# A change to a kernel

A Trainium2 kernel in raw Bass. Each change is traced through the code before it is run; then its result is given, and at the end why.

## The inputs

From the reference program:

~~~python
kernel_name = 'mk_gnn_ffn_d4_gnn_r32_3b1894'
~~~

The reference program's inputs, by name, type and shape:

~~~text
x: float32 [256, 768]
src: int32 [8192]
dst: int32 [8192]
edge_type_34: int32 [8192]
L0_gnn_W1: float32 [768, 6144]
L0_gnn_a_src1: float32 [8, 768]
L0_gnn_a_dst1: float32 [8, 768]
L0_gnn_b1: float32 [6144]
L0_gnn_W2: float32 [6144, 768]
L0_gnn_a_src2: float32 [1, 768]
L0_gnn_a_dst2: float32 [1, 768]
L0_gnn_b2: float32 [768]
L0_ffn_fc1_w: float32 [96, 768]
L0_ffn_fc1_b: float32 [96]
L0_ffn_fc2_w: float32 [768, 96]
L0_ffn_fc2_b: float32 [768]
L0_ffn_gate_pair: float32 [6, 2, 768]
L0_ffn_atom_in_w: float32 [5, 96, 768]
L0_ffn_atom_in_b: float32 [5, 96]
L0_ffn_atom_out_w: float32 [5, 768, 96]
L0_ffn_atom_out_b: float32 [5, 768]
L0_ffn_balance_bias: float32 [6, 2]
L1_gnn_W1: float32 [768, 6144]
L1_gnn_a_src1: float32 [8, 768]
L1_gnn_a_dst1: float32 [8, 768]
L1_gnn_b1: float32 [6144]
L1_gnn_W2: float32 [6144, 768]
L1_gnn_a_src2: float32 [1, 768]
L1_gnn_a_dst2: float32 [1, 768]
L1_gnn_b2: float32 [768]
L1_ffn_W1: float32 [512, 768]
L1_ffn_b1: float32 [512]
L1_ffn_W2: float32 [768, 512]
L1_ffn_b2: float32 [768]
L1_ffn_Wo: float32 [768, 768]
L1_ffn_bo: float32 [768]
L1_ffn_gamma: float32 [768]
L1_ffn_beta: float32 [768]
L2_gnn_W: float32 [768, 768]
L2_gnn_b: float32 [768]
L2_ffn_router_w: float32 [768, 8]
L2_ffn_router_b: float32 [8]
L2_ffn_w1: float32 [8, 768, 64]
L2_ffn_w2: float32 [8, 768, 64]
L2_ffn_w3: float32 [8, 64, 768]
L3_gnn_W_rel: float32 [34, 768, 768]
L3_gnn_W_root: float32 [768, 768]
L3_gnn_b_rgcn: float32 [768]
L3_gnn_W_gcn: float32 [768, 768]
L3_gnn_b_gcn: float32 [768]
L3_ffn_Wr: float32 [768, 8]
L3_ffn_br: float32 [8]
L3_ffn_W1: float32 [8, 768, 96]
L3_ffn_b1: float32 [8, 96]
L3_ffn_W2: float32 [8, 96, 768]
L3_ffn_b2: float32 [8, 768]
L3_ffn_ln_g: float32 [768]
L3_ffn_ln_b: float32 [768]
~~~

## The kernel

This version passes the check below. Parts that the changes do not touch are left out, as marked.

~~~python
from contextlib import ExitStack, contextmanager
import numpy as np
import concourse.bass as bass
from concourse import mybir
FP32 = mybir.dt.float32
BF16 = mybir.dt.bfloat16
FP32R = mybir.dt.float32r
INT32 = mybir.dt.int32
UINT32 = mybir.dt.uint32
ALU = mybir.AluOpType
ACT = mybir.ActivationFunctionType
AX = mybir.AxisListType
P = 128
N = 256
M = N // P
D = 768
K = D // P
# ... lines 18 to 22 left out
REL = 34
HALF = D // 2
# ... lines 25 to 30 left out
NCLS, ATOMS, FH = 6, 5, 96
INNER = 512
EXP2, HID2 = 8, 64
EXP3, HID3 = 8, 96
# ... lines 35 to 43 left out
        before = self.n
# ... lines 45 to 49 left out
def gnn_ffn_kernel(nc, t):
    ctx = ExitStack()
    with ctx:
# ... lines 53 to 59 left out
        x_sb = sb("x_sb", [P, M, D])
        xT_hi = sb("xT_hi", [P, K, N], FP32R)
        xT_lo = sb("xT_lo", [P, K, N], FP32R)
# ... lines 63 to 67 left out
        h_sb = z_b[:, :, :].rearrange("p (m a) n -> p m (a n)", m=M)
# ... lines 69 to 73 left out
        ge = spare[:, 0:M * EXP3 * (HID3 + 1)].rearrange("p (m e h) -> p m e h", m=M, e=EXP3)
        a_bc = sb("a_bc", [P, 2, D])
        gamma_bc, beta_bc = a_bc[:, 0, :], a_bc[:, 1, :]
# ... lines 77 to 116 left out
        stats = sb("stats", [P, M, 2, 6])
        mv = sb("mv", [P, M, 2])
        std = sb("std", [P, M])
        rstd = sb("rstd", [P, M])
# ... lines 121 to 128 left out
        rw_hi = sb("rw_hi", [P, K * 8], FP32R)
        rw_lo = sb("rw_lo", [P, K * 8], FP32R)
        rb = sb("rb", [P, 8])
        lg = sb("lg", [P, 16, M, 8])
# ... lines 133 to 149 left out
        bank = [ctx.enter_context(nc.psum_tensor(f"bank{i}", [P, 512], FP32)) for i in range(8)]
# ... lines 151 to 157 left out
        w_used = sem("w_used")
# ... lines 159 to 172 left out
        ln_var, ln_std, ln_xn, ln_t, ln_high, ln_low = [sem("ln_" + s) for s in ("var", "std", "xn", "t", "high", "low")]
# ... lines 174 to 178 left out
        sum_mm, att2_mm, out_ready = sem("sum_mm"), sem("att2_mm"), sem("out_ready")
        f_mm = [sem(f"ffn{s}_mm") for s in range(4)]
        f_act = [sem(f"ffn{s}_act") for s in range(4)]
        f_dve = [sem(f"ffn{s}_dve") for s in range(4)]
        atoms_kept, atoms_t = sem("atoms_kept"), sem("atoms_t")
        g_mm, g_kept, g_high, g_low, g_out = [sem("gcn_" + s) for s in ("mm", "kept", "high", "low", "out")]
        rw_high, rw_low = sem("rw_high"), sem("rw_low")
        r_count, r_mm, r_high, r_low, r_out, r_acc = [sem("rel_" + s) for s in ("count", "mm", "high", "low", "out", "acc")]
# ... lines 187 to 189 left out
        stored = sem("stored")
        C_GAT, C_FFN0, C_FFN1, C_GCN2, C_FFN2, C_ROOT, C_REL, C_GCN3, C_FFN3 = (0, 20), 18, 38, 41, 42, 45, 46, 81, 82
        def nth(c):
            return c - 1 if c < C_GAT[1] else c - 3
        NTH_GAT = (0, 18)
        def half_of(c):
            return (c + 1) % 2 if c in (C_FFN0, C_FFN0 + 1) else c % 2
        SHAPES = {C_FFN0: (P, (3, 3), (ATOMS + 1) * FH), C_FFN0 + 1: (FH + 1, (3, 3), D), C_FFN1: (P, (3, 3), INNER),
                  C_FFN1 + 1: (P, (3, 1), D), C_FFN2: (P, (3, 3), INNER), C_FFN2 + 1: (P, (3, 3), INNER),
                  C_FFN2 + 2: (P, (3, 1), D), C_FFN3 + 1: (HID3 + 1, (3, 3), D), C_FFN3 + 2: (HID3 + 1, (1, 1), D)}
        WHOLE = (P, (3, 3), D)
        def used(c):
            return c + 3
# ... lines 203 to 206 left out
        def flat(ap):
            return ap.rearrange("p a b -> p (a b)")
        NODE_BANKS = [[(3, 0, 512, 0), (5, 0, 256, 512)], [(6, 0, 512, 0), (7, 0, 256, 512)]]
        SUM_BANKS = [[(0, 0, 512, 0), (2, 0, 256, 512)], [(1, 0, 512, 0), (2, 256, 512, 512)]]
        TURNED = [((2, 3), (1, 4)), ((0, 1), (4, 2)), ((0, 1), (2, 4)), ((0, 1), (2, 4)), ((0, 1), (2, 4)), ((2, 4), (6, 7)),
                  ((0, 1), (4, 3)), ((4, 7), (1, 6)), ((2, 4), (6, 7))]
        AGG_BANKS = [[(3, 0, 512, 0), (5, 0, 256, 512)], [(0, 0, 512, 0), (1, 0, 256, 512)]]
        def turned_half(buf, m, half):
            return buf[:, 3 * half:3 * half + 3, m * P:(m + 1) * P]
        def turned_bank(i, m, half):
            return bank[TURNED[i][m][half]][:, 0:3 * P].rearrange("p (k n) -> p k n", k=3)
        SUMMED = [(0, SUM_BANKS[0][1]), (1, SUM_BANKS[1][1]), (0, SUM_BANKS[0][0]), (1, SUM_BANKS[1][0])]
        HT3 = [[flat(ap[0:HID3 + 1, 2 * j:2 * j + 2, :]) for ap in (hid_hi, hid_lo)] for j in range(3)] + \
              [[ap[0:HID3 + 1, 0, 0:512] for ap in (h_hi, h_lo)]]
        ZT = [flat(ap[0:FH + 1, 2:6, :])[:, 0:ATOMS * P] for ap in (hid_hi, hid_lo)]
        REL_C = [aT_hi, aT_lo]
        REL_BANKS = [[(0, 0, 512, 0), (2, 0, 256, 512)], [(1, 0, 512, 0), (6, 0, 256, 512)]]
        REL_T = [(hid_hi, hid_lo), (xT_hi, xT_lo)]
        block = ctx.enter_context(nc.Block())
        @block.sync
        def _(sp):
            sp.dma_start(x_sb[:, :, :], row_tiles(t["x"], P)).then_inc(ld_x, 16)
            for j, name in enumerate(("src", "dst", "edge_type_34")):
                sp.dma_start(edge_i[:, j, :], t[name]).then_inc(ld_edge, 16)
            def load(n, dram, shape=WHOLE):
                rows_, tiles, cols = shape
                even = rows_ - rows_ % 16
                for p in range(2):
                    part = row_tiles(dram, rows_)[:, p * tiles[0]:p * tiles[0] + tiles[p], :]
                    sp.wait_ge(w_high[p], n)
                    sp.wait_ge(w_low[p], n)
                    sp.dma_start(w_in[0:even, p, 0:tiles[p], 0:cols], part[0:even]).then_inc(w_full[p], 16)
                    if even < rows_:
                        sp.dma_start(w_in[even:rows_, p, 0:tiles[p], 0:cols], part[even:rows_]).then_inc(w_row[p], 16)
            def load_chunk(c, dram):
                load(nth(c), dram, SHAPES.get(c, WHOLE))
            def gat(layer):
                w1, w2, n0 = t[f"L{layer}_gnn_W1"], t[f"L{layer}_gnn_W2"], NTH_GAT[layer]
                load(n0 + 1, w1[:, 0:D])
                if layer == 0:
                    sp.wait_ge(zeroed, 1)
                    sp.dma_start(table.rearrange("(p t) n -> p t n", p=P),
                                 zrow[:, :].unsqueeze(1).to_broadcast([P, ROWS // P, N])).then_inc(cleared, 16)
                with sp.Fori(0, HEADS - 1) as h:
# ... lines 251 to 262 left out
            load_chunk(C_FFN2 + 1, t["L2_ffn_w2"])
            load_chunk(C_FFN2 + 2, t["L2_ffn_w3"])
            load_chunk(C_ROOT, t["L3_gnn_W_root"])
            with sp.Fori(0, REL) as r:
                load(r + nth(C_REL), t["L3_gnn_W_rel"][bass.ds(r * D, D), :])
            load_chunk(C_GCN3, t["L3_gnn_W_gcn"])
# ... lines 269 to 278 stand in the diff
            pool.memset(zrow[:, :], 0.0).then_inc(zeroed, 1)
            pool.memset(ones[:, :], 1.0).then_inc(consts, 1)
            pool.memset(zero[:, :], 0.0).then_inc(consts, 1)
            pool.memset(hat[:, :], 1.0).then_inc(w_used, 2)
            pool.memset(first[:, :], 0.0).then_inc(b_taken, 1)
# ... lines 284 to 331 left out
            for p in range(2):
# ... lines 333 to 338 left out
                if p == 0:
                    pool.wait_ge(e_added, 16 * ET + 16)
                    pool.wait_ge(r_count, REL - 1)
# ... lines 342 to 346 left out
        def _(pe):
            def mm(out, lhsT, rhs, start=True, stop=True, **kw):
                return pe.matmul(out, lhsT, rhs, start=start, stop=stop, **kw)
            def mm3(outs, lhsT, start, stop, **kw):
                for a in range(2):
                    for out, rhs in outs:
                        for b in range(2 - a):
                            last = mm(out, lhsT[a], rhs[b], start and a + b == 0, stop and a == 1, **kw)
                return last
            def part(hi, lo, *idx):
                return hi[idx], lo[idx]
# ... lines 358 to 360 left out
            def chunk(c):
                weights(nth(c))
# ... lines 363 to 366 left out
            def idle(b, n):
                for _ in range(n):
                    mm(bank[b][:, :], zero[:, 0:P], zero[:, :])
# ... lines 370 to 377 left out
            def of_tile(i, m):
                def ready(k):
                    if m == 0 and k % 3 == 0:
                        pe.wait_ge(ln_low, 4 * i + k // 3 + 1)
                    if m == 1 and k == 0:
                        pe.wait_ge(ln_low, 4 * i + 4)
                    if m == 0 and k == 4 and i > 0:
                        turn_tile(i, 1)
                return ready
            def of_both(i):
                def ready(k):
                    if k % 3 == 0:
                        pe.wait_ge(ln_low, 4 * i + 3 + k // 3)
                return ready
            def pair(mark, before, k):
                if k % 2 == 0:
                    pe.wait_ge(mark, before + k // 2 + 1)
            def nodes(m, banks, lhs, rhs, ready=lambda k: None):
                n = len(lhs)
                for k in range(n):
                    ready(k)
                    last = mm3([(bank[b][:, c0:c1], rhs(k, o, o + c1 - c0)) for (b, c0, c1, o) in banks[m]],
                               lhs[k], k == 0, k == n - 1)
                return last
            def node_tile(hi, lo, m, ks):
                return [(hi[:, k, m * P:(m + 1) * P], lo[:, k, m * P:(m + 1) * P]) for k in range(ks)]
            def of_w(half, rows_=P):
                return lambda k, c0, c1: (w_hi[0:rows_, half, k, c0:c1], w_lo[0:rows_, half, k, c0:c1])
# ... lines 406 to 421 left out
            def gat(layer, between=lambda: None):
                c0, n0, b0 = C_GAT[layer], NTH_GAT[layer], layer * HEADS
                def up(h, n, first=False):
                    for m, banks in ((0, (5, 6)), (1, (3, 4))):
# ... lines 426 to 437 left out
                        last.then_inc(*((h_mm, 1) if m == 0 else (w_used, 2 if first else 1)))
                def down(h, n, i0, i1):
# ... lines 440 to 448 left out
                    if i1 == M * K:
                        last.then_inc(w_used, 1)
                def down_last(h, n):
# ... lines 452 to 454 left out
                    for j in range(3):
# ... lines 456 to 458 left out
                        for m, (b, c0_, c1, o) in SUMMED:
# ... lines 460 to 465 left out
                            if b == 1:
                                last.then_inc(w_used, 2)
# ... lines 468 to 510 left out
            def count():
                pe.wait_ge(ln_low, 4)
# ... lines 513 to 534 left out
            for k in range(K):
                if k % 3 == 0:
                    pe.wait_ge(ln_low, 4 + k // 3 + 1)
                last = mm3([(bank[3][0:NCLS, 0:ATOMS * FH], of_w(1)(k, FH, (ATOMS + 1) * FH))],
                           part(xT_hi, xT_lo, slice(0, P), k, slice(0, NCLS)), k == 0, k == K - 1)
            last.then_inc(f_mm[0], 1)
# ... lines 541 to 544 left out
            last.then_inc(w_used, 1)
# ... lines 546 to 553 left out
            pe.wait_ge(f_dve[0], 3)
            mm(bank[5][0:FH + 1, 0:2 * NCLS], ones[0:NCLS, 0:FH + 1], flat(wdiag[:, :, :])).then_inc(f_mm[0], 1)
            idle(0, 19)
            pe.wait_ge(f_dve[0], 7)
            chunk(C_FFN0 + 1)
            hid0 = [part(hid_hi, hid_lo, slice(0, FH + 1), 0, slice(m * P, (m + 1) * P)) for m in range(M)]
            nodes(0, NODE_BANKS, [hid0[0]] + [(ZT[0][:, d * P:(d + 1) * P], ZT[1][:, d * P:(d + 1) * P]) for d in range(ATOMS)],
                  of_w(0, FH + 1)).then_inc(f_mm[0], 1)
            pe.wait_ge(e_cntT_low, 1)
            nodes(1, NODE_BANKS, [hid0[1]], of_w(0, FH + 1)).then_inc(w_used, 1)
# ... lines 564 to 578 left out
            chunk(C_FFN1)
            columns(INNER // P, 0, xT_hi, xT_lo, K, 3, (f_mm[1], w_used), of_both(3))
            chunk(C_FFN1 + 1)
            columns(K, 1, hid_hi, hid_lo, INNER // P, 5, (f_mm[1], f_mm[1], w_used), lambda k: pair(f_dve[1], 0, k))
            chunk(C_FFN1 + 2)
            nodes(0, NODE_BANKS, node_tile(xT_hi, xT_lo, 0, K), of_w(0), lambda k: pair(f_dve[1], 2, k)).then_inc(f_mm[1], 1)
            nodes(1, NODE_BANKS, node_tile(xT_hi, xT_lo, 1, K), of_w(0)).then_inc(w_used, 1)
            def gcn(s, half, c, i, n):
                turn_tile(i, 0, n)
                idle(TURNED[i][1][0], 2)
                chunk(c)
                nodes(0, NODE_BANKS, node_tile(xT_hi, xT_lo, 0, K), of_w(half), of_tile(i, 0)).then_inc(g_mm, 1)
                nodes(1, NODE_BANKS, node_tile(xT_hi, xT_lo, 1, K), of_w(half), of_tile(i, 1)).then_inc(w_used, 1)
                pe.wait_ge(e_cntT_low, 1)
                for sm in range(M):
                    idle(AGG_BANKS[1][0][0], 0 if sm else 2)
                    pe.wait_ge(g_low, 2 * s + sm + 1)
                    for m in range(M):
                        last = mm3([(bank[b][:, c0:c1], of_h(sm, o, o + c1 - c0)) for (b, c0, c1, o) in AGG_BANKS[m]],
                                   part(cntT_hi, cntT_lo, slice(0, P), sm, slice(m * P, (m + 1) * P)), sm == 0, sm == M - 1,
# ... lines 599 to 611 stand in the diff
            def gated(m, half, ready):
                for k in range(K):
                    ready(k)
                    last = mm3([(bank[((3, 5), (4, 7))[m][half]][:, :], of_w(half)(k, 0, INNER))],
# ... lines 616 to 624 stand in the diff
            pe.wait_ge(x_many, 1)
            mm(bank[1][:, 0:2], ones[:, :], many[:, 0:2]).then_inc(x_type, 1)
            for m in range(M):
                idle(2, 4 if m else 0)
                pe.wait_ge(f_dve[2], 2 + m)
                for j in range(2):
                    for k in (2 * j, 2 * j + 1):
                        last = pe.transpose(bank[3 + j][:, (k % 2) * N + m * P:(k % 2) * N + (m + 1) * P],
                                            flat(neg_b[:, 2 * m:2 * m + 2, :])[:, k * P:(k + 1) * P], ident[:, :])
                    if m == 1:
                        last.then_inc(f_mm[2], 1)
            chunk(C_FFN2 + 2)
            nodes(0, NODE_BANKS, node_tile(hid_hi, hid_lo, 0, INNER // P), of_w(0), lambda k: pair(f_dve[2], 3, k)).then_inc(f_mm[2], 1)
            nodes(1, NODE_BANKS, node_tile(hid_hi, hid_lo, 1, INNER // P), of_w(0)).then_inc(w_used, 1)
            pe.wait_ge(x_rows, 1)
            turn_tile(6, 0, 3)
            idle(4, 2)
            def product(m, lhs, half, ready=lambda k: None):
                for k in range(K):
                    ready(k)
                    last = mm3([(bank[b][:, c0:c1], of_w(half)(k, o, o + c1 - c0)) for (b, c0, c1, o) in REL_BANKS[m]],
# ... lines 646 to 648 left out
            product(0, node_tile(xT_hi, xT_lo, 0, K), 1, of_tile(6, 0)).then_inc(r_out, 1)
            product(1, node_tile(xT_hi, xT_lo, 1, K), 1, of_tile(6, 1)).then_inc(w_used, 1)
# ... lines 651 to 659 left out
            def excess():
                pe.wait_ge(r_count, REL + 1)
# ... lines 662 to 668 left out
            def relation(r, half, following):
                pe.wait_ge(r_low, r * 3 + 3)
                weights(r + nth(C_REL))
                pe.wait_ge(r_acc, r * 2 + 1)
                product(0, node_tile(*REL_T[half], 0, K), half).then_inc(r_out, 1)
                following()
                pe.wait_ge(r_acc, r * 2 + 2)
                product(1, node_tile(*REL_T[half], 1, K), half).then_inc(w_used, 1)
            pe.wait_ge(x_low, 1)
            mean(0, 0)
            idle(7, 7)
            with pe.Fori(0, REL // 2 - 1) as i:
                relation(i * 2, 0, lambda: mean(i * 2 + 1, 1))
                relation(i * 2 + 1, 1, lambda: mean(i * 2 + 2, 0))
            relation(REL - 2, 0, lambda: mean(REL - 1, 1))
            relation(REL - 1, 1, excess)
            pe.wait_ge(r_low, REL * 3 + 3)
            weights(REL + nth(C_REL))
            pe.wait_ge(r_acc, REL * 2 + 1)
            product(0, node_tile(*REL_T[0], 0, K), 0).then_inc(w_used, 1)
            gcn(1, 1, C_GCN3, 7, 2)
# ... lines 690 to 714 stand in the diff
            act.dma_start(b1c[:, 0, :], t["L0_gnn_b1"]).then_inc(ld_const, 16)
            act.dma_start(b1c[:, 1, :], t["L1_gnn_b1"]).then_inc(ld_const, 16)
            act.dma_start(bb[:, :], t["L0_ffn_balance_bias"]).then_inc(ld_const, 16)
            act.dma_start(sbias[0:FH, 0:ATOMS + 1], t["ffn0_bias"]).then_inc(ld_const, 16)
            act.dma_start(sbias[:, 6:10], t["L1_ffn_b1"]).then_inc(ld_const, 16)
            act.dma_start(sbias[:, 10:16], t["L1_ffn_b2"]).then_inc(ld_const, 16)
            def row_bc(out, dram, mark):
                act.dma_start(out, dram.partition_broadcast(P)).then_inc(mark, 16)
            def load_heads(layer, h):
                for j, a in enumerate(("a_src1", "a_dst1")):
                    row_bc(a_bc[:, j, :], t[f"L{layer}_gnn_{a}"][bass.ds(h, 1), :].rearrange("a n -> (a n)"), ld_a)
            def load_key(b):
                act.wait_ge(b_same, b)
                act.dma_start(flat(key_row[:, :, :]), key_rows[bass.ds(b, 1), :].rearrange("a n -> (a n)").partition_broadcast(P)).then_inc(ld_key, 16)
            def load_last(layer):
                for j, a in enumerate(("a_src2", "a_dst2")):
                    row_bc(a_bc[:, j, :], t[f"L{layer}_gnn_{a}"][0, :], ld_a)
            def keep(out, ps, mark, func=ACT.Copy, **kw):
                act.activation(out, ps, func, **kw).then_inc(mark, 1)
            odd_rows = [0, 0]
            def high(n, free, half, shape=WHOLE, parts=(0, 1), loaded=None):
                rows_, tiles, cols = shape
                act.wait_ge(w_used, free)
                for p in parts:
                    act.wait_ge(w_full[p], (n if loaded is None else loaded) * 16)
                    if rows_ % 16:
# ... lines 741 to 748 stand in the diff
                    deviations[0] += 1
                    act.wait_ge(ln_var, deviations[0])
                    keep(std[:, m:m + 1], mv[:, m, 1:2], ln_std, ACT.Sqrt, bias=LN_EPS)
            def evict_tile(i, m):
                for half in range(2):
                    act.wait_ge(ln_t, 4 * i + 2 * m + half + 1)
                    keep(turned_half(xT_hi, m, half), turned_bank(i, m, half), ln_high)
            def tile_by_tile(i):
                for m in range(M):
                    deviation(m)
                    evict_tile(i, m)
            def attend(u, ahead):
                act.wait_ge(masked, u + 1)
                for m in range(M):
                    keep(prob[:, m, :], leaky[:, m, :], exped, ACT.Exp, bias=small[:, m:m + 1])
                ahead()
                act.wait_ge(aT_mm, u + 1)
                keep(flat(aT_hi[:, :, :]), bank[7][:, :], aT_high)
            def gat(layer, after):
                c0, n0, b0 = C_GAT[layer], NTH_GAT[layer], layer * HEADS
                def head(h, ahead, first_head=False, last_head=False):
                    u = h + 9 * layer
                    for m, banks in ((0, (5, 6)), (1, (3, 4))):
                        if m == 0:
                            act.wait_ge(h_mm, h + (HEADS * layer + 1))
                        else:
                            act.wait_ge(w_used, h * 2 + used(c0))
# ... lines 776 to 782 left out
                    def kept(j):
                        act.wait_ge(att_mm, a + (j + 1))
                        for k in (2 * j, 2 * j + 1):
                            last = act.activation(z_b[:, k, :], bank[(5, 3, 4)[j]][:, (k % 2) * N:(k % 2 + 1) * N], ACT.Identity,
                                                  bias=b1_head[:, k:k + 1])
# ... lines 788 to 820 left out
                for i, (m, (b, c0_, c1, o)) in enumerate(SUMMED):
                    act.wait_ge(*((w_used, used(c0 + 17)) if b == 1 else (sum_mm, 2 * layer + max(i, 1))))
# ... lines 823 to 836 left out
            act.dma_start(flat(key_row[:, :, :]), key_rows[0, :].partition_broadcast(P)).then_inc(ld_key, 16)
# ... lines 838 to 844 left out
            act.wait_ge(f_mm[0], 1)
# ... lines 846 to 848 left out
            act.wait_ge(f_dve[0], 1)
            keep(gate[:, 8:11], gate[:, 0:3], f_act[0], ACT.Sqrt)
            act.wait_ge(f_dve[0], 2)
            keep(gate[:, 24:25], gate[:, 22:23], f_act[0], ACT.Tanh, scale=0.5)
            act.wait_ge(w_used, used(C_FFN0))
            keep(hrow[0:FH, :], bank[4][0:FH, 0:N], f_act[0], ACT.Gelu, bias=sbias[0:FH, 0:1])
            act.wait_ge(atoms_t, 1)
            for a in range(ATOMS):
                keep(hat[0:FH, a * NCLS:(a + 1) * NCLS], bank[2][0:FH, a * NCLS:(a + 1) * NCLS], f_act[0], ACT.Gelu,
                     bias=sbias[0:FH, a + 1:a + 2])
            act.wait_ge(f_dve[0], 4)
            keep(hid_hi[0:FH + 1, 0, :], hrow, f_act[0])
            act.wait_ge(f_dve[0], 6)
# ... lines 862 to 872 left out
            for c in range(INNER // P):
                act.wait_ge(*((f_mm[1], 1) if c < 2 else (w_used, used(C_FFN1))))
                for out in (z_b, hid_hi):
                    keep(out[:, c, :], bank[3 + c // 2][:, (c % 2) * N:(c % 2 + 1) * N], f_act[1], ACT.Relu,
                         bias=sbias[:, 6 + c:7 + c])
            high_chunk(C_FFN1 + 2)
            for c in range(K):
                act.wait_ge(*((f_mm[1], 2 + c // 2) if c < 4 else (w_used, used(C_FFN1 + 1))))
                for out in (neg_b, xT_hi):
                    keep(out[:, c, :], bank[5 + c // 2][:, (c % 2) * N:(c % 2 + 1) * N], f_act[1], ACT.Identity,
                         bias=sbias[:, 10 + c:11 + c])
            high_chunk(C_GCN2)
            def gcn(s, c):
                act.wait_ge(e_dinv, 1)
                for m in range(M):
                    act.wait_ge(*((g_mm, s + 1) if m == 0 else (w_used, used(c))))
# ... lines 889 to 904 left out
            act.wait_ge(f_dve[2], 1)
            keep(lg[:, 2, :, :], lg[:, 1, :, :], f_act[2], ACT.Exp)
            act.wait_ge(w_used, used(C_FFN2))
# ... lines 908 to 910 left out
            for j in range(2):
                act.wait_ge(f_mm[2], 3 + j)
# ... lines 913 to 920 left out
            for m in range(M):
                act.wait_ge(*((f_mm[2], 5) if m == 0 else (w_used, used(C_FFN2 + 2))))
# ... lines 923 to 930 left out
            def round_means(r, half, more):
# ... lines 932 to 935 left out
                for j in range(3):
                    act.wait_ge(r_mm, r * 3 + (j + 1))
                    keep(flat(REL_T[half][0][:, 2 * j:2 * j + 2, :]), bank[3 + j][:, :], r_high)
            with act.Fori(0, REL // 2 - 1) as i:
                for half in range(2):
                    round_means(i * 2 + half, half, True)
            for r in (REL - 2, REL - 1):
                round_means(r, r % 2, False)
            for p in range(2):
                act.wait_ge(w_gathered[p], 48)
                high(REL + nth(C_REL), REL + used(C_REL - 2), 0, parts=(p,), loaded=REL + nth(C_REL) - 1)
            for j in range(3):
                act.wait_ge(r_mm, REL * 3 + (j + 1))
                keep(REL_T[0][0][:, 2 * j:2 * j + 2, 0:P], bank[3 + j][:, 0:N].rearrange("p (k n) -> p k n", k=2), r_high)
            high_chunk(C_GCN3)
            evict_tile(7, 0)
            evict_tile(7, 1)
            act.dma_start(rw[:, :].rearrange("p (k e) -> p k e", k=K), row_tiles(t["L3_ffn_Wr"], P)).then_inc(ld_mid, 16)
            row_bc(rb[:, :], t["L3_ffn_br"], ld_mid)
            row_bc(hbias_bc[:, :], t["L3_ffn_b1"], ld_mid)
            row_bc(gamma_bc[:, :], t["L3_ffn_ln_g"], ld_mid)
            row_bc(beta_bc[:, :], t["L3_ffn_ln_b"], ld_mid)
            high_chunk(C_FFN3)
# ... lines 959 to 970 stand in the diff
                keep(HT3[j][0], bank[3 + j][0:HID3 + 1, :], f_act[3])
            deviation(0, 1)
        @block.vector
        def _(dve):
            step = Steps(dve, dve_step)
            add_, mul, mx = ALU.add, ALU.mult, ALU.max
            def tt(out, a, b, op):
                return dve.tensor_tensor(out, a, b, op)
            def ts(out, a, s1, op0, s2=None, op1=None):
                return dve.tensor_scalar(out, a, s1, s2, op0, op1) if op1 is not None else dve.tensor_scalar(out, a, s1, None, op0)
            def dot(out, a, b, acc, op0=mul, op1=add_):
                return dve.tensor_tensor_reduce(out=out, in0=a, in1=b, scale=1.0, scalar=0.0, op0=op0, op1=op1, accum_out=acc)
            def low_of(out, whole, high_, mark):
                tt(out, whole, high_.bitcast(FP32), ALU.subtract).then_inc(mark, 1)
            def low(n, half, shape=WHOLE, parts=(0, 1)):
                rows_, tiles, cols = shape
                for p in parts:
                    dve.wait_ge(w_high[p], n + 1)
                    low_of(w_lo[0:rows_, half, 3 * p:3 * p + tiles[p], 0:cols], w_in[0:rows_, p, 0:tiles[p], 0:cols],
                           w_hi[0:rows_, half, 3 * p:3 * p + tiles[p], 0:cols], w_low[p])
            def low_chunk(c, parts=(0, 1)):
                low(nth(c), half_of(c), SHAPES.get(c, WHOLE), parts)
            moments_taken = [0]
            def moments(buf, m):
                for j in range(2):
                    last = dve.bn_stats(stats[:, m, j, :], buf[:, m, j * HALF:(j + 1) * HALF])
                step(last)
                dve.bn_aggr(mv[:, m, :], flat(stats[:, m, :, :])).then_inc(ln_var, 1)
                moments_taken[0] += 1
                dve.wait_ge(ln_std, moments_taken[0])
                step(dve.reciprocal(rstd[:, m:m + 1], std[:, m:m + 1]))
            def stats_of(m):
                for j in range(2):
                    last = dve.bn_stats(stats[:, m, j, :], x_sb[:, m, j * HALF:(j + 1) * HALF])
                step(last)
                dve.bn_aggr(mv[:, m, :], flat(stats[:, m, :, :])).then_inc(ln_var, 1)
                moments_taken[0] += 1
            def scaled(m, before=0):
                dve.wait_ge(ln_std, moments_taken[0] - before)
                step(dve.reciprocal(rstd[:, m:m + 1], std[:, m:m + 1]))
                ts(xn[:, m, :], x_sb[:, m, :], mv[:, m, 0:1], ALU.subtract, rstd[:, m:m + 1], mul).then_inc(ln_xn, 1)
            def low_tile(i, m):
                for half in range(2):
                    dve.wait_ge(ln_high, 4 * i + 2 * m + half + 1)
                    low_of(turned_half(xT_lo, m, half), turned_bank(i, m, half), turned_half(xT_hi, m, half), ln_low)
            def biased(bias):
                dve.wait_ge(ld_bias, 16 * (bias + 1))
# ... lines 1018 to 1024 stand in the diff
                scaled(0)
                stats_of(1)
# ... lines 1027 to 1032 stand in the diff
            def scores(u, layer, ahead, together=False):
                dve.wait_ge(ld_a, u * 32 + 32)
                def h_parts(m):
                    dve.wait_ge(h_high, u * 4 + (m + 3 if together else 2 * m + 2))
                    low_of(h_lo[:, m, :], h_sb[:, m, :], h_hi[:, m, :], h_low)
                for j, m in ((0, 0), (1, 0), (0, 1), (1, 1)):
                    dve.wait_ge(h_kept, u * 4 + (m + 3 if together else 2 * m + 2))
                    last = dot(junk[:, :], h_sb[:, m, :], a_bc[:, j, :], scal[:, 2 * j + m:2 * j + m + 1])
# ... lines 1041 to 1047 left out
                for m in range(M):
                    last = dve.scalar_tensor_tensor(score[:, m, :], bank[7][:, 0:N], scal[:, 2 + m:3 + m], mask[:, m, :], add_, add_)
                step(last)
                step(dve.scalar_tensor_tensor(flat(leaky[:, :, :]), flat(score[:, :, :]), 0.2, flat(score[:, :, :]), mul, mx))
# ... lines 1052 to 1077 left out
            def gat(layer):
                c0, n0 = C_GAT[layer], NTH_GAT[layer]
                step(ts(flat(mask[:, :, :]), flat(cnt[:, layer, :, :]), 0.0, ALU.is_equal, NONE, mul))
                def head(h, first_head=False, last_head=False):
# ... lines 1082 to 1086 left out
                    def negative(j):
                        dve.wait_ge(z_kept, a + (j + 1))
                        ts(flat(neg_b[:, 2 * j:2 * j + 2, :]), flat(z_b[:, 2 * j:2 * j + 2, :]), 0.0, ALU.min).then_inc(z_neg, 1)
                    def unit(j):
                        dve.wait_ge(z_exp, a + (j + 1))
                        dve.scalar_tensor_tensor(flat(neg_b[:, 2 * j:2 * j + 2, :]), flat(neg_b[:, 2 * j:2 * j + 2, :]), -1.0,
                                                 flat(z_b[:, 2 * j:2 * j + 2, :]), add_, mx).then_inc(elu, 1)
# ... lines 1094 to 1122 left out
                def stream(m):
# ... lines 1124 to 1143 left out
            dve.scalar_tensor_tensor(key[:, :], key[:, :], float(N), edge_f[:, 1, :], mul, add_).then_inc(key_made, 1)
# ... lines 1145 to 1176 left out
            dve.tensor_reduce(deg[:, :], cnt[:, 0, :, :], AX.X, add_).then_inc(e_deg, 1)
# ... lines 1178 to 1184 left out
            last.then_inc(f_dve[0], 1)
            dve.wait_ge(f_act[0], 1)
# ... lines 1187 to 1191 left out
            tt(gate[:, 22:23], gate[:, 20:21], gate[:, 21:22], ALU.subtract).then_inc(f_dve[0], 1)
            step(tt(gate[:, 30:31], gate[:, 20:21], gate[:, 21:22], ALU.is_ge))
            ts(gate[:, 31:32], gate[:, 30:31], -1.0, mul, 1.0, add_)
            dve.wait_ge(f_act[0], 2)
# ... lines 1196 to 1201 left out
            last.then_inc(f_dve[0], 1)
            step(dve.memset(hrow[FH:FH + 1, :], 1.0))
            low_chunk(C_FFN0 + 1, parts=(1,))
            dve.wait_ge(f_act[0], 3)
            dve.memset(hrow[:, 0:NCLS], 0.0).then_inc(f_dve[0], 1)
            dve.wait_ge(e_std, 1)
            dve.reciprocal(dinv[:, :], sd[:, :]).then_inc(e_dinv, 1)
            dve.wait_ge(f_act[0], 4 + ATOMS)
            low_of(hid_lo[0:FH + 1, 0, :], hrow, hid_hi[0:FH + 1, 0, :], f_dve[0])
            dve.wait_ge(f_mm[0], 2)
# ... lines 1212 to 1216 left out
            last.then_inc(f_dve[0], 1)
            dve.wait_ge(f_act[0], 5 + ATOMS)
# ... lines 1219 to 1222 left out
            def ffn0_out(m):
                dve.wait_ge(*((f_mm[0], 3) if m == 0 else (w_used, used(C_FFN0 + 1))))
# ... lines 1225 to 1231 left out
            def affine_out(m, bias):
                for (b, c0, c1, o) in NODE_BANKS[m]:
                    if bias:
                        last = tt(h_sb[:, m, o:o + c1 - c0], bank[b][:, c0:c1], hbias_bc[:, o:o + c1 - c0], add_)
                    else:
                        last = dve.tensor_copy(h_sb[:, m, o:o + c1 - c0], bank[b][:, c0:c1])
                step(last)
                moments(h_sb, m)
                step(dve.scalar_tensor_tensor(h_sb[:, m, :], h_sb[:, m, :], mv[:, m, 0:1], gamma_bc[:, :], ALU.subtract, mul))
                return dve.scalar_tensor_tensor(x_sb[:, m, :], h_sb[:, m, :], rstd[:, m:m + 1], x_sb[:, m, :], mul, add_)
            low_chunk(C_FFN1 + 1, parts=(1,))
            for j in range(2):
                dve.wait_ge(f_act[1], 4 * j + 4)
# ... lines 1245 to 1254 left out
            for m in range(M):
                last = dot(rtmp[:, m, :], rsel[:, m, :], iota[:, 0:REL], many[:, 2 + m:3 + m])
            step(last)
            step(tt(many[:, 2:3], many[:, 2:3], many[:, 3:4], add_))
            ts(many[:, 0:1], many[:, 2:3], float(D), mul)
            ts(many[:, 1:2], many[:, 2:3], float(N), mul).then_inc(x_many, 1)
            for j in range(3):
                dve.wait_ge(f_act[1], 8 + 4 * j + 4)
                low_of(xT_lo[:, 2 * j:2 * j + 2, :], neg_b[:, 2 * j:2 * j + 2, :], xT_hi[:, 2 * j:2 * j + 2, :], f_dve[1])
            low_chunk(C_GCN2)
            for m in range(M):
                dve.wait_ge(*((f_mm[1], 4) if m == 0 else (w_used, used(C_FFN1 + 2))))
                step(affine_out(m, True))
                stats_of(m)
                scaled(m)
                low_tile(4, m)
            biased(2)
            def gcn_low(s):
                for m in range(M):
                    dve.wait_ge(g_kept, 4 * s + 2 * m + 2)
                    dve.wait_ge(g_high, 4 * s + 2 * m + 2)
# ... lines 1276 to 1289 stand in the diff
            gcn_out(0)
            def bc(ap):
                return ap.to_broadcast([P, M, 8])
            i8 = iota8[:, :].unsqueeze(1).to_broadcast([P, M, 8])
            def first_max(p, o):
                step(dve.tensor_reduce(lg[:, o, :, 0], lg[:, p, :, :], AX.X, mx))
                step(tt(lg[:, o + 1, :, :], lg[:, p, :, :], bc(lg[:, o, :, 0:1]), ALU.is_equal))
                step(tt(lg[:, o + 1, :, :], lg[:, o + 1, :, :], i8, mul))
                step(dve.tensor_reduce(lg[:, o + 2, :, 0], lg[:, o + 1, :, :], AX.X, ALU.min))
                step(tt(lg[:, o + 3, :, :], i8, bc(lg[:, o + 2, :, 0:1]), ALU.is_equal))
            def route(s):
                dve.wait_ge(f_mm[s], s - 1)
                step(tt(lg[:, 0, :, :], bank[0][:, 0:M * 8].rearrange("p (m e) -> p m e", m=M),
                        rb[:, :].unsqueeze(1).to_broadcast([P, M, 8]), add_))
                step(dve.tensor_reduce(lg[:, 15, :, 0], lg[:, 0, :, :], AX.X, mx))
                tt(lg[:, 1, :, :], lg[:, 0, :, :], bc(lg[:, 15, :, 0:1]), ALU.subtract).then_inc(f_dve[s], 1)
                dve.wait_ge(f_act[s], 1)
                step(dve.tensor_reduce(lg[:, 15, :, 1], lg[:, 2, :, :], AX.X, add_))
                step(dve.reciprocal(lg[:, 15, :, 2], lg[:, 15, :, 1]))
                step(tt(lg[:, 3, :, :], lg[:, 2, :, :], bc(lg[:, 15, :, 2:3]), mul))
            low_chunk(C_FFN2 + 1)
# ... lines 1311 to 1313 left out
            for m, b in enumerate((5, 7)):
                dve.wait_ge(f_act[2], 2 + m)
                dve.wait_ge(*((f_mm[2], 2) if m == 0 else (w_used, used(C_FFN2 + 1))))
# ... lines 1317 to 1319 left out
                tt(hm, hm, lg[:, 7, m, :].unsqueeze(2).to_broadcast([P, EXP2, HID2]), mul).then_inc(f_dve[2], 1)
            for j in range(2):
                dve.wait_ge(f_act[2], 4 + j)
                low_of(flat(hid_lo[:, 2 * j:2 * j + 2, :]), bank[3 + j][:, :], flat(hid_hi[:, 2 * j:2 * j + 2, :]), f_dve[2])
            low_chunk(C_ROOT)
            def counts(half, landed):
                dve.wait_ge(ld_ct[half], landed)
                ts(flat(REL_C[half][:, :, :]), flat(ct[:, half, :, :]), EXACT, ALU.min).then_inc(r_count, 1)
# ... lines 1328 to 1332 left out
            tt(xrow_f[:, K:K + M], widx[:, 0:M], rstar[:, 1:2].to_broadcast([P, M]), add_).then_inc(x_rows, 1)
            def gated_out(m):
                dve.wait_ge(f_act[2], 7 + 2 * m)
# ... lines 1336 to 1346 left out
            def excess(landed):
                dve.wait_ge(ld_excess, landed)
                step(ts(flat(prob[:, :, :]), flat(ct[:, 0, :, :]), -EXACT, add_, 0.0, mx))
                tt(REL_C[0][:, :, 0:P], prob[:, :, 0:P], prob[:, :, P:N], add_).then_inc(r_count, 1)
            def summed(u, m):
                dve.wait_ge(*((r_out, u + 1) if m == 0 else (w_used, u + used(C_ROOT))))
# ... lines 1353 to 1380 left out
            with dve.Fori(1, REL // 2) as i:
                for half in range(2):
# ... lines 1383 to 1386 left out
                    low(r + nth(C_REL), half)
# ... lines 1388 to 1390 left out
            dve.wait_ge(r_acc, REL * 2 - 1)
            accumulate(REL - 2, 1)
            low(nth(C_REL) + REL, 0)
            accumulate(REL - 1, 0)
            for j in range(3):
                dve.wait_ge(r_high, REL * 3 + (j + 1))
                low_of(REL_T[0][1][:, 2 * j:2 * j + 2, 0:P], bank[3 + j][:, 0:N].rearrange("p (k n) -> p k n", k=2),
                       REL_T[0][0][:, 2 * j:2 * j + 2, 0:P], r_low)
            accumulate(REL - 1, 1)
            low_chunk(C_GCN3)
            dve.wait_ge(r_acc, REL * 2 + 2)
            dve.wait_ge(w_used, used(C_REL + REL))
            for m in range(M):
                weighted(m, REL_BANKS[0], xinv[:, m:m + 1]).then_inc(ln_xn, 1)
            low_tile(7, 0)
# ... lines 1406 to 1413 stand in the diff
            first_max(8, 9)
            step(tt(lg[:, 13, :, 0], lg[:, 4, :, 0], lg[:, 9, :, 0], add_))
            step(dve.reciprocal(lg[:, 13, :, 1], lg[:, 13, :, 0]))
            step(tt(lg[:, 7, :, :], lg[:, 7, :, :], bc(lg[:, 4, :, 0:1]), mul))
            step(tt(lg[:, 12, :, :], lg[:, 12, :, :], bc(lg[:, 9, :, 0:1]), mul))
            step(tt(lg[:, 14, :, :], lg[:, 7, :, :], lg[:, 12, :, :], add_))
            step(tt(lg[:, 14, :, :], lg[:, 14, :, :], bc(lg[:, 13, :, 1:2]), mul))
            dve.wait_ge(ld_mid, LD_MID[3])
            for m in range(M):
# ... lines 1423 to 1444 stand in the diff
    a = {name: np.asarray(v) for name, v in inputs.items()}
    arrays = {}
    def put(name, v):
        arrays[name] = np.ascontiguousarray(v)
    plain = ["x", "L0_gnn_W1", "L0_gnn_W2", "L0_gnn_a_src1", "L0_gnn_a_dst1", "L0_gnn_a_src2", "L0_gnn_a_dst2",
# ... lines 1450 to 1483 left out
~~~

## The check

Each version is built for the chip and then run in the instruction-level simulator with its race detector on. The run must end, and the outputs must be finite and agree with the reference within bounds. A version can fail by a data race, a semaphore race, a deadlock, NaN or inf, wrong values, a read of memory that it has not written, or a refusal by the build. The simulator fills memory that was never written with NaN and refuses most reads of bytes that still belong to an earlier tile.

## Change 1, to the kernel above

~~~diff
--- before.py
+++ after.py
@@ -269,10 +269,12 @@
             load_chunk(C_FFN3, t["L3_ffn_W1"])
             load_chunk(C_FFN3 + 1, t["ffn3_out"][0:K * (HID3 + 1), :])
             load_chunk(C_FFN3 + 2, t["ffn3_out"][K * (HID3 + 1):, :])
-            for m in range(M):
-                sp.wait_ge(out_ready, m + 1)
-                sp.dma_start(t["out"][m * P:(m + 1) * P, :], x_sb[:, m, :]).then_inc(stored, 16)
-            sp.wait_ge(stored, 16 * M)
+            sp.wait_ge(out_ready, 1)
+            sp.dma_start(t["out"][0:P, :], x_sb[:, 0, :]).then_inc(stored, 16)
+            for j in range(2):
+                sp.wait_ge(out_ready, j + 2)
+                sp.dma_start(t["out"][P:N, j * HALF:(j + 1) * HALF], x_sb[:, 1, j * HALF:(j + 1) * HALF]).then_inc(stored, 16)
+            sp.wait_ge(stored, 16 * 3)
         @block.gpsimd
         def _(pool):
             step = Steps(pool, pool_step)
@@ -599,13 +601,20 @@
                                    skip_group_check=True)
                         if sm == M - 1:
                             last.then_inc(g_out, 1)
-            def router(s):
-                pe.wait_ge(rw_low, s - 1)
-                for m in range(M):
-                    for k in range(K):
-                        last = mm3([(bank[0][:, m * 8:(m + 1) * 8], part(rw_hi, rw_lo, slice(0, P), slice(k * 8, (k + 1) * 8)))],
-                                   part(xT_hi, xT_lo, slice(0, P), k, slice(m * P, (m + 1) * P)), k == 0, k == K - 1)
-                last.then_inc(f_mm[s], 1)
+            def with_router(s, m, ready):
+                def route_step(k):
+                    return mm3([(bank[0][:, m * 8:(m + 1) * 8], part(rw_hi, rw_lo, slice(0, P), slice(k * 8, (k + 1) * 8)))],
+                               part(xT_hi, xT_lo, slice(0, P), k, slice(m * P, (m + 1) * P)), k == 0, k == K - 1)
+                def both(k):
+                    ready(k)
+                    if m == 0:
+                        route_step(k)
+                    elif k < 3:
+                        route_step(2 * k)
+                        last = route_step(2 * k + 1)
+                        if k == 2:
+                            last.then_inc(f_mm[s], 1)
+                return both
             gcn(0, 1, C_GCN2, 4, 3)
             turn_tile(5, 0, 8)
             idle(6, 2)
@@ -616,9 +625,9 @@
                                part(xT_hi, xT_lo, slice(0, P), k, slice(m * P, (m + 1) * P)), k == 0, k == K - 1)
                 return last
             chunk(C_FFN2)
-            gated(0, 0, of_tile(5, 0))
-            gated(1, 0, of_tile(5, 1)).then_inc(w_used, 1)
-            router(2)
+            pe.wait_ge(rw_low, 1)
+            gated(0, 0, with_router(2, 0, of_tile(5, 0)))
+            gated(1, 0, with_router(2, 1, of_tile(5, 1))).then_inc(w_used, 1)
             chunk(C_FFN2 + 1)
             gated(0, 1, lambda k: None).then_inc(f_mm[2], 1)
             gated(1, 1, lambda k: None).then_inc(w_used, 1)
@@ -690,25 +699,30 @@
             turn_tile(8, 0, 8)
             idle(6, 2)
             chunk(C_FFN3)
-            nodes(0, NODE_BANKS, node_tile(xT_hi, xT_lo, 0, K), of_w(0), of_tile(8, 0)).then_inc(f_mm[3], 1)
-            pe.wait_ge(ln_low, 4 * 8 + 4)
-            router(3)
-            nodes(1, NODE_BANKS, node_tile(xT_hi, xT_lo, 1, K), of_w(0)).then_inc(w_used, 1)
-            idle(4, 14)
-            pe.wait_ge(f_dve[3], 3)
-            for j in range(4):
-                for e in (2 * j, 2 * j + 1):
-                    for m in range(M):
+            pe.wait_ge(rw_low, 2)
+            nodes(0, NODE_BANKS, node_tile(xT_hi, xT_lo, 0, K), of_w(0), with_router(3, 0, of_tile(8, 0))).then_inc(f_mm[3], 1)
+            nodes(1, NODE_BANKS, node_tile(xT_hi, xT_lo, 1, K), of_w(0), with_router(3, 1, of_tile(8, 1))).then_inc(w_used, 1)
+            idle(4, 8)
+            for m in range(M):
+                pe.wait_ge(f_dve[3], 4 + m)
+                for j in range(4):
+                    for e in (2 * j, 2 * j + 1):
                         last = pe.transpose(bank[3 + j][0:HID3 + 1, (e % 2) * N + m * P:(e % 2) * N + (m + 1) * P],
                                             ge[:, m, e, :], ident[:, :])
-                last.then_inc(f_mm[3], 1)
-            pe.wait_ge(f_dve[3], 7)
+                    if m == 1:
+                        last.then_inc(f_mm[3], 1)
             chunk(C_FFN3 + 1)
-            chunk(C_FFN3 + 2)
-            for m in range(M):
-                last = nodes(m, NODE_BANKS, [[ap[:, (e % 2) * N + m * P:(e % 2) * N + (m + 1) * P] for ap in HT3[e // 2]] for e in range(EXP3)],
-                             lambda e, a, b: of_w(1 - e // K, HID3 + 1)(e if e < K else (e - K) * 3, a, b))
-                last.then_inc(w_used, 1)
+            def hidden(m):
+                return [[ap[:, (e % 2) * N + m * P:(e % 2) * N + (m + 1) * P] for ap in HT3[e // 2]] for e in range(EXP3)]
+            def w_out(e, a, b):
+                return of_w(1 - e // K, HID3 + 1)(e if e < K else (e - K) * 3, a, b)
+            def hidden_low(e):
+                pair(f_dve[3], 5, e)
+                if e == K:
+                    chunk(C_FFN3 + 2)
+            nodes(0, NODE_BANKS, hidden(0), w_out, hidden_low).then_inc(w_used, 1)
+            for j, mark in enumerate((f_mm[3], w_used)):
+                nodes(0, [[(6 + j, 0, HALF, j * HALF)]], hidden(1), w_out).then_inc(mark, 1)
         @block.scalar
         def _(act):
             act.dma_start(bias_bc[:, :], t["L0_gnn_b2"].partition_broadcast(P)).then_inc(ld_bias, 16)
@@ -741,8 +755,8 @@
                         odd_rows[p] += 16
                         act.wait_ge(w_row[p], odd_rows[p])
                     keep(w_hi[0:rows_, half, 3 * p:3 * p + tiles[p], 0:cols], w_in[0:rows_, p, 0:tiles[p], 0:cols], w_high[p])
-            def high_chunk(c):
-                high(nth(c), used(c - 2), half_of(c), SHAPES.get(c, WHOLE), loaded=nth(c) - (1 if c > C_REL + REL else 0))
+            def high_chunk(c, parts=(0, 1)):
+                high(nth(c), used(c - 2), half_of(c), SHAPES.get(c, WHOLE), parts, nth(c) - (1 if c > C_REL + REL else 0))
             deviations = [0]
             def deviation(*tiles):
                 for m in tiles:
@@ -959,12 +973,17 @@
             gcn(1, C_GCN3)
             act.wait_ge(ld_mid, LD_MID[3])
             keep(rw_hi[:, :], rw[:, :], rw_high)
-            tile_by_tile(8)
-            high_chunk(C_FFN3 + 1)
+            deviation(0)
+            evict_tile(8, 0)
+            deviation(1)
+            high_chunk(C_FFN3 + 1, parts=(0,))
+            evict_tile(8, 1)
+            high_chunk(C_FFN3 + 1, parts=(1,))
             act.wait_ge(f_dve[3], 1)
             keep(lg[:, 2, :, :], lg[:, 1, :, :], f_act[3], ACT.Exp)
-            act.wait_ge(f_dve[3], 2)
-            keep(h_sb[:, :, :], h_sb[:, :, :], f_act[3], ACT.Gelu_apprx_tanh)
+            for m in range(M):
+                act.wait_ge(f_dve[3], 2 + m)
+                keep(h_sb[:, m, :], h_sb[:, m, :], f_act[3], ACT.Gelu_apprx_tanh)
             high_chunk(C_FFN3 + 2)
             for j in range(4):
                 act.wait_ge(f_mm[3], 3 + j)
@@ -1018,7 +1037,7 @@
                 for m in range(M):
                     last = tt(x_sb[:, m, :], x_sb[:, m, :], bias_bc[:, :], add_)
                 step(last)
-            def boundary(i, stream, bias=None, after_first=lambda: None):
+            def boundary(i, stream, bias=None, after_first=lambda: None, before_last=lambda: None):
                 step(stream(0))
                 stats_of(0)
                 step(stream(1))
@@ -1027,6 +1046,7 @@
                 low_tile(i, 0)
                 after_first()
                 scaled(1)
+                before_last()
                 low_tile(i, 1)
                 if bias is not None:
                     biased(bias)
@@ -1276,14 +1296,14 @@
                     low_of(h_lo[:, m, :], h_sb[:, m, :], h_hi[:, m, :], g_low)
                 dve.wait_ge(rw_high, s + 1)
                 low_of(rw_lo[:, :], rw[:, :], rw_hi[:, :], rw_low)
-            def gcn_out(s):
+            def gcn_out(s, before_last=lambda: None):
                 def stream(m):
                     dve.wait_ge(g_out, 2 * s + m + 1)
                     for (b, c0, c1, o) in AGG_BANKS[m]:
                         xs = x_sb[:, m, o:o + c1 - c0]
                         last = dve.scalar_tensor_tensor(xs, bank[b][:, c0:c1], dinv[:, m:m + 1], xs, mul, add_)
                     return last
-                boundary(5 + 3 * s, stream)
+                boundary(5 + 3 * s, stream, before_last=before_last)
             dve.wait_ge(e_dinv, 1)
             low_chunk(C_FFN2)
             gcn_low(0)
@@ -1406,8 +1426,8 @@
             low_tile(7, 1)
             low_chunk(C_FFN3)
             gcn_low(1)
-            gcn_out(1)
-            low_chunk(C_FFN3 + 1)
+            gcn_out(1, lambda: low_chunk(C_FFN3 + 1, parts=(0,)))
+            low_chunk(C_FFN3 + 1, parts=(1,))
             route(3)
             first_max(3, 4)
             step(dve.scalar_tensor_tensor(lg[:, 8, :, :], lg[:, 7, :, :], -2.0, lg[:, 3, :, :], mul, add_))
@@ -1423,22 +1443,36 @@
                 dve.wait_ge(*((f_mm[3], 1) if m == 0 else (w_used, used(C_FFN3))))
                 for (b, c0, c1, o) in NODE_BANKS[m]:
                     last = tt(h_sb[:, m, o:o + c1 - c0], bank[b][:, c0:c1], hbias_bc[:, o:o + c1 - c0], add_)
-            last.then_inc(f_dve[3], 1)
-            dve.wait_ge(f_act[3], 2)
+                last.then_inc(f_dve[3], 1)
             for m in range(M):
+                dve.wait_ge(f_act[3], 2 + m)
                 dve.tensor_copy(ge[:, m, :, HID3], lg[:, 14, m, :])
-                last = tt(ge[:, m, :, 0:HID3], h_sb[:, m, :].rearrange("p (e h) -> p e h", e=EXP3),
-                          lg[:, 14, m, :].unsqueeze(2).to_broadcast([P, EXP3, HID3]), mul)
-            last.then_inc(f_dve[3], 1)
+                tt(ge[:, m, :, 0:HID3], h_sb[:, m, :].rearrange("p (e h) -> p e h", e=EXP3),
+                   lg[:, 14, m, :].unsqueeze(2).to_broadcast([P, EXP3, HID3]), mul).then_inc(f_dve[3], 1)
+            for j in range(4):
+                dve.wait_ge(f_act[3], 4 + j)
+                low_of(HT3[j][1], bank[3 + j][0:HID3 + 1, :], HT3[j][0], f_dve[3])
             low_chunk(C_FFN3 + 2)
-            for j in range(4):
-                dve.wait_ge(f_act[3], 3 + j)
-                low_of(HT3[j][1], bank[3 + j][0:HID3 + 1, :], HT3[j][0], f_dve[3])
             plus_beta()
-            for m in range(M):
-                dve.wait_ge(w_used, used(C_FFN3 + 1 + m))
-                affine_out(m, False).then_inc(out_ready, 1)
-                dve.wait_ge(out_ready, m + 1)
+            dve.wait_ge(w_used, used(C_FFN3 + 1))
+            affine_out(0, False).then_inc(out_ready, 1)
+            dve.wait_ge(out_ready, 1)
+            halves = [slice(j * HALF, (j + 1) * HALF) for j in range(2)]
+            for j in range(2):
+                dve.wait_ge(*((f_mm[3], 7) if j == 0 else (w_used, used(C_FFN3 + 2))))
+                last = dve.bn_stats(stats[:, 1, j, :], bank[6 + j][:, 0:HALF])
+            step(last)
+            dve.bn_aggr(mv[:, 1, :], flat(stats[:, 1, :, :])).then_inc(ln_var, 1)
+            for j in range(2):
+                last = dve.scalar_tensor_tensor(h_sb[:, 1, halves[j]], bank[6 + j][:, 0:HALF], mv[:, 1, 0:1], gamma_bc[:, halves[j]],
+                                                ALU.subtract, mul)
+            moments_taken[0] += 1
+            dve.wait_ge(ln_std, moments_taken[0])
+            step(last)
+            step(dve.reciprocal(rstd[:, 1:2], std[:, 1:2]))
+            for j in range(2):
+                dve.scalar_tensor_tensor(x_sb[:, 1, halves[j]], h_sb[:, 1, halves[j]], rstd[:, 1:2], x_sb[:, 1, halves[j]],
+                                         mul, add_).then_inc(out_ready, 1)
 def kernel(**inputs):
     import concourse.bacc as bacc
     from concourse.bass_utils import run_bass_kernel_spmd
~~~

### Trace

1. Hunks in order.
- SP: output store split into one whole tile and two halves; `out_ready` 1, 2, 3; `stored` 48.
- PE `with_router`: router products into bank 0 interleaved with `gated`/`nodes`; `rw_low`, `f_mm[s]`.
- PE FFN2: `rw_low` 1 awaited earlier, router folded in.
- PE FFN3: router folded in, `idle(4, 8)`, transposes per tile into banks 3..6, output products paced by `pair(f_dve[3], 5, e)`, tile 1 into banks 6 and 7.
- ACT: `high_chunk` gains `parts`; chunk 83 split around `evict_tile(8, 1)`; Gelu per tile.
- DVE: `before_last` hook in `boundary`/`gcn_out`; `low_chunk(C_FFN3 + 1)` split; `f_dve[3]` per tile; `low_of(HT3...)` before `low_chunk(C_FFN3 + 2)`; final layer norm in halves from banks 6 and 7.

2. Stores. DVE raises `out_ready` once in `affine_out(0, False).then_inc(out_ready, 1)`, then once per half. SP waits 1, then `j + 2` = 2 and 3. Columns are 0:384 and 384:768. Each half is written before its increment. Three DMAs give `stored` = 48 = `16 * 3`. Closed.

3. Router, m = 0. At each k, `ready(k)` waits `ln_low` for that half of tile 0, then `route_step(k)` writes bank 0 columns 0:8. Could DVE still be reading bank 0 as `AGG_BANKS[1]`? In `boundary`, `step(stream(1))` stands before `low_tile(i, 0)`, whose increments produce `ln_low` >= 4i+1. Closed.

4. Router, m = 1. k = 0, 1, 2 run route steps 0,1 / 2,3 / 4,5, and k = 2 increments `f_mm[s]`. At k = 0 `of_tile(i, 1)` waits `ln_low >= 4i + 4`, so all six slices of xT tile 1 exist. Does the m = 1 `first_mm` harm columns 0:8? The Trainium skill's PSUM page says it clears written-bits over the bank, not data; the m = 0 group is already finished at its k = 5. The other open groups lie in banks 3/5, 6/7, 3 or 4. Closed.

5. Router counts. For s = 2, `f_mm[2]` goes to 1 at the router and 2 at `gated(0, 1)`; `route` waits 1, and DVE's hidden tile 0 waits 2. For s = 3, `nodes(0)` gives 1 and the router 2; `route(3)` waits 2. `rw_low` reaches 1 and 2 at the end of `gcn_low(0)` and `gcn_low(1)`, before `gcn_out`, so moving the PE wait earlier forms no cycle.

6. Split chunk 83 (half 1). ACT part 0 waits `w_used >= used(81)` = 84, reached after the GCN3 products, before any of this. ACT order is `deviation(1)`, part 0, `evict_tile(8, 1)`. DVE order is `scaled(1)`, low of part 0, `low_tile(8, 1)`. PE's `turn_tile(8, 1)` at k = 4 depends on `scaled(1)`, on `ln_low` of tile 0 and on the `rw_low` and chunk 82 waits ahead of the loop, none on part 0. No cycle. The loads of chunk 84 wait `w_high`/`w_low` per part; both parts come. `odd_rows` counts per part, so splitting the call keeps its values.

7. `f_act[3]`/`f_dve[3]`/`f_mm[3]` in FFN3. `f_act[3]`: Exp 1, Gelu 2 and 3, HT3 copies 4..7; DVE waits `2 + m` and `4 + j`. `f_dve[3]`: route 1, hidden tiles 2 and 3, `ge` 4 and 5, HT3 lows 6..9. ACT waits `2 + m`, PE waits `4 + m`, and `pair` waits 6, 7, 8, 9 at e = 0, 2, 4, 6. `f_mm[3]`: 1, 2, transposes 3..6, half product 7. All counts agree.

8. Transposes. At `f_dve[3] >= 4`, `ge[:, 0]` is complete; DVE may still write `ge[:, 1]`, a disjoint slice. Target bank 6 was read by DVE for hidden tile 1, which ended at `f_dve[3]` = 3. `idle(4, 8)` writes bank 4, whose turned tile was read before `ln_low` 34. ACT reads bank 3+j only after `f_mm[3] >= 3 + j`, raised by the last transpose into it. Closed.

9. First output product. `nodes(0, NODE_BANKS, hidden(0), w_out, hidden_low)` uses `NODE_BANKS[0]` = bank 3 columns 0:512 and bank 5 columns 0:256. At e = 0, `hidden_low(0)` waits only `f_dve[3] >= 6`, then `mm3` writes bank 3 (three matmuls) and bank 5 (three matmuls). Who still needs those banks? The transposed hidden data sits in banks 3, 4, 5, 6 for j = 0..3. ACT copies it with `keep(HT3[j][0], bank[3 + j][0:HID3 + 1, :], f_act[3])`, and DVE reads it again in `low_of(HT3[j][1], bank[3 + j][0:HID3 + 1, :], HT3[j][0], f_dve[3])`. `f_dve[3]` = 6 says only that j = 0 is done, so bank 3 is free.

10. Bank 5 is j = 2. Its DVE read ends at `f_dve[3]` = 8, which PE awaits only at e = 4. Its ACT read ends at `f_act[3]` = 6, which DVE awaits only before that j = 2 read. Does another PE wait close it? `chunk(C_FFN3 + 1)` concerns the weights of chunk 83, whose lows precede `route(3)` on DVE; `weights` itself is left out, but its argument names only that chunk. `chunk(C_FFN3 + 2)`, whose lows do follow the HT3 lows on DVE, comes only at e == K = 6. The removed `pe.wait_ge(f_dve[3], 7)`, then the count after all four lows, was what ordered this. Nothing printed replaces it for bank 5.

11. By hand: DVE raises 6, then reads bank 4 (512 columns) and bank 5. PE starts at 6 with three 512-column matmuls into bank 3, then a `first_mm` matmul into bank 5 columns 0:256, partitions 0:127. These overwrite the transposes for e = 4 that DVE must still subtract from. Even if timing let one side finish first, no semaphore orders the pair. The PSUM page also makes a TensorE write beside a VectorE or ScalarE access to one bank and quadrant a collision.

12. Remaining places. Tile 1's products into banks 6 and 7 follow e = 6's wait of 9, so bank 6's reads are over; bank 7's last read was at `f_dve[3]` = 3. DVE reads bank 6 at `f_mm[3]` 7 while PE writes bank 7, different banks. Weight columns are `j * HALF` onward, matching the destinations. `w_used` reaches 86 then 87 as awaited. `ln_var` and `ln_std` gain one step each per tile, with ACT's `deviation(0, 1)` matching.

13. Weighing: one fault, the unordered overwrite of bank 5 by the first output product while ACT/DVE reads of HT3[2] are pending. It is missing on every schedule as an ordering, and the race detector meets it before the values are compared. The forecast is a data race in PSUM.

Verdict before the run: it fails with a data race (chance of passing: 4 in 100).

### Result

The version failed with a data race.

~~~text
PsumBankConflict: PSUM bank conflict (core 0): PE WRITE(bank5) and the earlier Activation READ(bank5) both use PSUM bank 5, partitions 0-31, and nothing orders them: the earlier instruction is Activation instruction #888 and engine PE is only synchronized with Activation instructions through #886.
Prior Instruction I-4193 : ACT Activation wait:S[ffn3_mm]>=5 out=[dt.float32r@hid_hi_set+1024:[[1536, 97], [1, 512]]] in=[dt.float32@bank5_set:[[512, 97], [1, 512]], 0, 1, 0] func=ActivationFunctionType.Copy  update:S[ffn3_act]++1
Current Instruction I-3227 :  PE Matmult out=[dt.float32@bank5_set:[[512, 128], [1, 256]]] in=[dt.float32r@w_hi_set+5120:[[9216, 97], [1, 256]], dt.float32r@hid_hi_set:[[1536, 97], [1, 128]]] start_tensor_calc=True stop_tensor_calc=False tile_size=(128, 128) tile_position=(0, 0) 
~~~

## Trying a fix

Steps 9 to 11 of the trace found this fault: PE instruction I-3227, 256 columns of `bank5`, is the e = 0 product, and Activation I-4193 is the j = 2 copy waiting `f_mm[3]` at 5. Bank 2 frees the product of bank 5 and keeps the pacing. A like gap is mended: `mv` had no wait.

~~~diff
--- before.py
+++ after.py
@@ -208,4 +208,5 @@
             return ap.rearrange("p a b -> p (a b)")
         NODE_BANKS = [[(3, 0, 512, 0), (5, 0, 256, 512)], [(6, 0, 512, 0), (7, 0, 256, 512)]]
+        OUT_BANKS = [[(3, 0, 512, 0), (2, 0, 256, 512)]]
         SUM_BANKS = [[(0, 0, 512, 0), (2, 0, 256, 512)], [(1, 0, 512, 0), (2, 256, 512, 512)]]
         TURNED = [((2, 3), (1, 4)), ((0, 1), (4, 2)), ((0, 1), (2, 4)), ((0, 1), (2, 4)), ((0, 1), (2, 4)), ((2, 4), (6, 7)),
@@ -721,5 +722,5 @@
                 if e == K:
                     chunk(C_FFN3 + 2)
-            nodes(0, NODE_BANKS, hidden(0), w_out, hidden_low).then_inc(w_used, 1)
+            nodes(0, OUT_BANKS, hidden(0), w_out, hidden_low).then_inc(w_used, 1)
             for j, mark in enumerate((f_mm[3], w_used)):
                 nodes(0, [[(6 + j, 0, HALF, j * HALF)]], hidden(1), w_out).then_inc(mark, 1)
@@ -1250,6 +1251,6 @@
                     last = tt(x_sb[:, m, :], x_sb[:, m, :], beta_bc[:, :], add_)
                 step(last)
-            def affine_out(m, bias):
-                for (b, c0, c1, o) in NODE_BANKS[m]:
+            def affine_out(m, bias, banks=NODE_BANKS):
+                for (b, c0, c1, o) in banks[m]:
                     if bias:
                         last = tt(h_sb[:, m, o:o + c1 - c0], bank[b][:, c0:c1], hbias_bc[:, o:o + c1 - c0], add_)
@@ -1456,5 +1457,5 @@
             plus_beta()
             dve.wait_ge(w_used, used(C_FFN3 + 1))
-            affine_out(0, False).then_inc(out_ready, 1)
+            affine_out(0, False, OUT_BANKS).then_inc(out_ready, 1)
             dve.wait_ge(out_ready, 1)
             halves = [slice(j * HALF, (j + 1) * HALF) for j in range(2)]
@@ -1464,4 +1465,5 @@
             step(last)
             dve.bn_aggr(mv[:, 1, :], flat(stats[:, 1, :, :])).then_inc(ln_var, 1)
+            dve.wait_ge(ln_var, moments_taken[0] + 1)
             for j in range(2):
                 last = dve.scalar_tensor_tensor(h_sb[:, 1, halves[j]], bank[6 + j][:, 0:HALF], mv[:, 1, 0:1], gamma_bc[:, halves[j]],
~~~

Bank 2 last held tile 0's turned half, whose reads end before the `ln_low` waits that PE has passed, and bank 3 is free at `f_dve[3]` 6. `affine_out` reads the same pair of banks after `w_used` 86. The added `ln_var` wait orders the mean before its use, and its count follows `moments_taken`. Only an unprinted late use of bank 2, or a further hidden fault, stands against a pass. Chance of passing: 86 in 100.

The patched version passed the check.

The run confirms the patch as a whole; it was not run on a chip. It cures the fault: no output product touches bank 5 any more, and the pacing by `pair(f_dve[3], 5, e)` stays. The added `ln_var` wait was not tested alone, and it holds back the two DVE instructions that read `mv[:, 1, 0:1]` until the mean is written. Another place to mend is the transposes, with their copies and subtractions, which could use other banks.

## Why change 1 failed

The rule that decides the case is that a TensorE write must be ordered against every ScalarE and VectorE access to the same bank and quadrant, and after the reads that need the old data; the Trainium skill's PSUM page asks for a guard by bank and quadrant. Before the change, `pe.wait_ge(f_dve[3], 7)` stood ahead of the product, after all four subtractions.

A chip would be exposed too: by that page, such a pair raises `PSUM_COLLISION` when the two accesses overlap in time, and a product that comes early also overwrites data that ACT or DVE still needs.

The trace in hindsight. The forecast was right, for the right cause: steps 9 to 11 decided it. The message names ACT's read; step 11 stressed DVE's, and step 10 covered both. Step 11 has the order of the matmuls wrong: `mm3` loops over `a` outside the outputs, so only two matmuls into bank 3 come before the first into bank 5, and bank 3's third follows bank 5's first two. The forecast does not rest on this.

Step 13 is incomplete: "one fault". The final layer norm issues `dve.bn_aggr(mv[:, 1, :]...)` and then reads `mv[:, 1, 0:1]` as a scalar with no wait between; the trace never tested this. The Trainium skill's VectorE page reports that a `tensor_reduce` statistic used so by the next instruction is read stale. The failing run stopped earlier, so no run showed this gap. The patched version waits `ln_var` there first.

The recounted values 6 to 9 of `f_dve[3]` and 3 to 7 of `f_mm[3]` hold. Step 10 used `weights`, whose body is left out, by its argument only; the message confirms that it did not order ACT's read of bank 5.

To carry over. When one wait for all the readers of several PSUM banks becomes staged waits, list the banks that each product writes and check that a wait ahead of the first write to each bank covers that bank's last reader. When a VectorE statistic feeds the next instruction as a scalar, look for a wait between them.
